# A change to a kernel

A Trainium2 kernel in raw Bass. Each change is traced through the code before it is run; then its result is given, and at the end why.

## The inputs

From the reference program:

~~~python
kernel_name = 'mk_adaln_attn_ffn_d1_seqx_r8_04c0f9'
~~~

The reference program's inputs, by name, type and shape:

~~~text
x: float32 [8, 128, 128]
itok_B_0_63: int32 [8]
condB_zX: float32 [8]
condB_zY: float32 [8]
condB_zR: float32 [8]
L0_cond_W: float32 [64, 128, 128]
L0_cond_b: float32 [64, 128]
L0_attn_Wq: float32 [128, 128]
L0_attn_bq: float32 [128]
L0_attn_Wk: float32 [128, 128]
L0_attn_bk: float32 [128]
L0_attn_Wv: float32 [128, 128]
L0_attn_bv: float32 [128]
L0_attn_Wo: float32 [128, 128]
L0_attn_bo: float32 [128]
L0_attn_Wq_lsr: float32 [16, 8, 32]
L0_attn_Wk_lsr: float32 [16, 8, 32]
L0_ffn_Wg: float32 [128, 8]
L0_ffn_W1: float32 [8, 128, 256]
L0_ffn_W2: float32 [8, 128, 256]
L0_ffn_W3: float32 [8, 256, 128]
~~~

## The kernel

This version passes the check below. Parts that the changes do not touch are left out, as marked.

~~~python
import concourse.bass as bass
from concourse import mybir
from contextlib import ExitStack
def adaln_attention_reaction_moe(
    nc: bass.Bass,
    x: bass.AP,
    category: bass.AP,
    coef_x: bass.AP,
    coef_y: bass.AP,
    coef_r: bass.AP,
    cond_w: bass.AP,
    cond_b: bass.AP,
# ... lines 13 to 27 left out
):
# ... lines 29 to 36 left out
    B, T, D = x.shape
    CATS = cond_w.shape[0]
    H, DH, RANK = wq_lsr.shape
    E, _, HID = w1.shape
    PAIRS = B // 2
    HALF = B // 2
    QR = 4
    QC = H // QR
    STEPS = 2 * B
    TOPK = 2
    SCALE = float(RANK) ** -0.5
    MASKED = -1e30
# ... lines 49 to 57 left out
    NOWHERE = 1 << 20
# ... lines 59 to 66 left out
    with ctx:
        def sb(name, shape, dt=F32):
            return ctx.enter_context(nc.sbuf_tensor(name, shape, dt))
        def pb(name, n=512):
            return ctx.enter_context(nc.psum_tensor(name, [128, n], F32))
        def sem(name):
            return ctx.enter_context(nc.semaphore(name))
        x_nat = sb("x_nat", [T, B, D])
        cond_w_sb = sb("cond_w_sb", [D, B, D])
        cond_b_sb = sb("cond_b_sb", [CATS, D])
        proj_w = sb("proj_w", [128, 3, D])
        wk_nat = sb("wk_nat", [128, D])
        lsr_nat = sb("lsr_nat", [128, 2, RANK])
        cols_in = sb("cols_in", [128, 3])
        bo_rows = sb("bo_rows", [T, D])
# ... lines 82 to 85 left out
        w12_nat = sb("w12_nat", [D, E, 2, HID])
        w3_sb = sb("w3_sb", [128, E, 2, D])
# ... lines 88 to 95 stand in the diff
        part_i = sb("part_i", [CATS, 1], I32)
        part_f = sb("part_f", [CATS, 1])
        expert_i = sb("expert_i", [T, 4, E], I32)
        expert_f = sb("expert_f", [T, 4, E])
# ... lines 100 to 113 left out
        proj_wT = sb("proj_wT", [D, 3, 128])
        lsrT = sb("lsrT", [RANK, 2, 128])
# ... lines 116 to 122 stand in the diff
        cond_bias = sb("cond_bias", [D, B])
        w12_hi = sb("w12_hi", [D, E, 2 * HID], F32R)
        w12_lo = sb("w12_lo", [D, E, 2 * HID], F32R)
        coef = sb("coef", [T, 2, B])
        xT = sb("xT", [D, B, T])
        hT = sb("hT", [D, B, T])
# ... lines 129 to 134 stand in the diff
        probs = sb("probs", [T, 3, 2 * QC, T])
        probsT = sb("probsT", [T, 2, 2 * QC, T])
# ... lines 137 to 194 left out
        partial = xT[:, 0:HALF, :]
        result = x_nat
# ... lines 197 to 199 left out
        ps_s = [pb("ps_s0", 1024), pb("ps_s1", 1024)]
        ps_t = pb("ps_t", 1024)
        ps_m = pb("ps_m")
        ps_u = pb("ps_u")
# ... lines 204 to 211 stand in the diff
        in_cols = sem("in_cols")
        in_rows = sem("in_rows")
# ... lines 214 to 219 left out
        c_causal = sem("c_causal")
        c_heads = sem("c_heads")
        c_slots = sem("c_slots")
        c_stencil = sem("c_stencil")
        c_iota = sem("c_iota")
        c_zero = sem("c_zero")
# ... lines 226 to 231 left out
        proj_tr = sem("proj_tr")
        proj_cp = sem("proj_cp")
        wo_tr = sem("wo_tr")
        wo_cp = sem("wo_cp")
        lsr_tr = sem("lsr_tr")
        lsr_cp = sem("lsr_cp")
# ... lines 238 to 243 stand in the diff
        onehot_done = sem("onehot_done")
        cb_mm = sem("cb_mm")
        cb_cp = sem("cb_cp")
# ... lines 247 to 251 left out
        xT_cp = [sem("xT_cp0"), sem("xT_cp1")]
        hT_mm = sem("hT_mm")
        hT_cp = sem("hT_cp")
        q_mm = sem("q_mm")
# ... lines 256 to 261 stand in the diff
        bv_mm = sem("bv_mm")
        bias_done = sem("bias_done")
# ... lines 264 to 321 left out
        def s_bank(n, i):
            return ps_s[n % 2][:, 512 * i:512 * i + 512]
# ... lines 324 to 352 left out
        def batches(u):
# ... lines 354 to 378 left out
        def _(sp):
# ... lines 380 to 393 left out
            sp.dma_start(x_nat[:, HALF:B, :], x[HALF:B].rearrange("b t d -> t b d")).then_inc(in_x[1], 16)
# ... lines 395 to 401 left out
            sp.dma_start(sorted_du.rearrange("(c k r) w -> c k (r w)", c=PARTS, r=16),
                         blank_rows.rearrange("(c k r) w -> c k (r w)", c=1, r=16)
                         .to_broadcast([PARTS, PART // 16, 16 * PAY])).then_inc(fill_out, 16)
# ... lines 405 to 427 left out
        def _(pool):
            pool.memset(ident[:, :], 0.0).then_inc(c_id, 1)
            pool.wait_ge(c_id, 1)
# ... lines 431 to 442 stand in the diff
                               base=0, pattern=[[-DH, QR], [-32, QC]], channel_multiplier=1).then_inc(c_heads, 1)
# ... lines 444 to 467 stand in the diff
                        [(0, T, 0, -2.0), (0, T, 1, 1.0), (0, T, -1, 1.0), (0, 1, -1, 2.0), (T - 1, 1, 2 - T, 2.0)]):
                    pool.wait_ge(c_stencil, n + 1)
                    cells = stencil[:, first:first + size]
                    pool.affine_select(out=cells, in_=cells, compare_op=ALU.not_equal, fill=value,
                                       base=base, pattern=[[-1, size]], channel_multiplier=1).then_inc(c_stencil, 1)
            def empty_rows():
                pool.memset(blank, 0.0).then_inc(c_fill, 1)
                pool.wait_ge(c_fill, 1)
                pool.iota(blank[:, :, D:D + 1].bitcast(I32).rearrange("p j a -> p (j a)"), pattern=[[0, PART // BLANK_P]],
                          base=NOWHERE, channel_multiplier=0).then_inc(c_fill, 1)
            def routing_constants():
# ... lines 479 to 484 left out
                pool.iota(base_i[:, :], pattern=[[REGION, E]], base=0, channel_multiplier=0).then_inc(c_route, 1)
                pool.iota(off_i[:, :, :], pattern=[[T * 32, HALF], [0, E]], base=0, channel_multiplier=0).then_inc(c_route, 1)
                pool.iota(order_i[:, :, :], pattern=[[E, HALF], [1, E]], base=0, channel_multiplier=0).then_inc(c_route, 1)
                pool.iota(starts_i[:, :, :], pattern=[[0, E], [T, B - 1]], base=T, channel_multiplier=0).then_inc(c_route, 1)
                pool.iota(tile_i[:, :, :], pattern=[[1, MORE], [0, E]], base=0, channel_multiplier=0).then_inc(c_route, 1)
                pool.wait_ge(c_route, 2)
                pool.affine_select(out=before_b[:, :], in_=before_b[:, :], compare_op=ALU.is_gt, fill=0.0,
                                   base=0, pattern=[[1, T]], channel_multiplier=-1).then_inc(c_route, 1)
                pool.affine_select(out=upto[:, :, :], in_=upto[:, :, :], compare_op=ALU.is_ge, fill=0.0,
                                   base=0, pattern=[[1, E], [-1, E]], channel_multiplier=0).then_inc(c_route, 1)
# ... lines 495 to 500 left out
                for k in range(TOPK):
                    pool.iota(pay[:, :, k, D:D + 1].bitcast(I32).rearrange("t b a -> t (b a)"),
                              pattern=[[TOPK * T, B]], base=k, channel_multiplier=TOPK).then_inc(c_lines, 1)
            def add_output_bias(half):
                pool.wait_ge(in_x[half], 16)
                part = slice(HALF * half, HALF * half + HALF)
                pool.tensor_tensor(xbo_all[:, part, :], x_nat[:, part, :],
                                   bo_rows[:, :].rearrange("t (a d) -> t a d", a=1).to_broadcast([T, HALF, D]),
                                   ALU.add).then_inc(xbo_done, 1)
            def split_w12(q):
# ... lines 511 to 518 left out
                for e, i in pieces:
# ... lines 520 to 529 stand in the diff
                sides, reacts, reacts_x, _ = terms(u)
# ... lines 531 to 534 left out
                for i, b in enumerate(range(here.start, here.stop)):
                    last = pool.tensor_scalar(reacts[:, i, :], x1[:, b, 1:D + 1], coef[:, 0, b:b + 1],
                                              coef[:, 1, b:b + 1], ALU.mult, ALU.add)
                last.then_inc(react_done, 1)
                pool.wait_ge(x1_edges, u + 1)
                pool.tensor_tensor(sides, x1[:, here, 0:D], x1[:, here, 2:D + 2], ALU.add).then_inc(side_done, 1)
                pool.wait_ge(react_done, u + 1)
                pool.tensor_tensor(reacts_x, reacts, x1[:, here, 1:D + 1], ALU.mult).then_inc(rx_done, 1)
            def repeat_du(u):
                pool.wait_ge(du_done, u + 1)
                pool.tensor_copy(pay[:, batches(u), 1, 0:D], pay[:, batches(u), 0, 0:D]).then_inc(pay_du, 1)
# ... lines 546 to 562 left out
            def return_tile(t):
                pool.wait_ge(y_cp, t + 1)
                pool.indirect_dma_start(
# ... lines 566 to 578 stand in the diff
            split_w12(2)
# ... lines 580 to 599 left out
        def _(act):
# ... lines 601 to 608 stand in the diff
                act.dma_start(cond_w_sb[:, b, :], cond_w[bass.ds(cat, 1), :, :].rearrange("a d h -> (a d) h"))\
                   .then_inc(in_cond_w[b], 16)
            def copy_q(half):
                bank = ps_u[:, :] if half else ps_s[0][:, 512:1024]
                act.wait_ge(q_mm, half + 1)
# ... lines 614 to 625 stand in the diff
                    act.wait_ge(invT_mm, b // 2)
                nc.scalar.activation(inv_rep[:, b % 2, :].rearrange("i (h d) -> i h d", d=DH),
                                     inv_sum[:, b, :].rearrange("i (h a) -> i h a", a=1).to_broadcast([T, H, DH]), ACT.Copy)\
                    .then_inc(inv_spread, 1)
            def copy_probsT_half(n, i):
                act.wait_ge(pT_done, 2 * n + 1 + i)
                act.wait_ge(av_done, n - 1)
                nc.scalar.activation(probsT[:, n % 2, QC * i:QC * i + QC, :],
                                     ps_t[:, 512 * i:512 * i + 512].rearrange("j (c i) -> j c i", c=QC), ACT.Copy)\
                    .then_inc(pT_cp[i], 1)
            def first_residual(u):
                act.wait_ge(o_done, u + 1)
                nc.scalar.activation(x1[:, batches(u), 1:D + 1], tail_bank(u)[:, 0:T].rearrange("t (b d) -> t b d", b=1),
                                     ACT.Copy).then_inc(x1_done, 1)
            def repeat_du(u):
# ... lines 641 to 649 stand in the diff
                    bank.rearrange("j (n r d) -> j n r d", r=QR, d=DH), ACT.Copy).then_inc(v_cp, 1)
            def exps(n, first, end):
                b, z = n // 2, n % 2
                for i in range(first, end):
# ... lines 654 to 658 left out
                    last = nc.scalar.activation(probs[:, n % 3, i, :], ps_s[z][:, T * i:T * i + T], ACT.Exp,
                                                bias=neg_max[:, z, i:i + 1], accum_out=row_sum[:, b, h:h + 1])
# ... lines 661 to 678 left out
            def tanh_gap(p):
# ... lines 680 to 682 left out
                nc.scalar.activation(gap_t[:, :], gap[:, :], ACT.Tanh, scale=0.5).then_inc(gap_tanh, 1)
            def round_x(g):
# ... lines 685 to 688 left out
                nc.scalar.activation(duT_hi[:, g % 2, 0:n, :],
                                     turned_x_bank(g)[:, 0:T * n].rearrange("d (n s) -> d n s", n=n),
                                     ACT.Copy).then_inc(x_hi, 1)
            def tanh_tile(t):
# ... lines 693 to 695 left out
                nc.scalar.activation(tanh_u[:, t % 2, :], uv_bank(t)[:, 0:HID], ACT.Tanh, scale=0.5)\
                    .then_inc(tanh_done, 1)
            def copy_turned(t):
# ... lines 699 to 701 left out
                nc.scalar.activation(hiddenT[:, t % 2, :, :], turn_bank(t).rearrange("h (c s) -> h c s", c=2), ACT.Copy)\
                    .then_inc(turn_cp, 1)
            def weigh_tile(t):
# ... lines 705 to 724 stand in the diff
                    copy_v(1)
# ... lines 726 to 730 left out
                if n % 4 == 3:
# ... lines 732 to 737 stand in the diff
            copy_invT(3)
# ... lines 739 to 774 left out
        def _(dve):
            def row_max(n, i):
                dve.wait_ge(s_done, n + 1)
                nc.vector.tensor_reduce(neg_max[:, n % 2, QC * i:QC * i + QC],
                                        s_bank(n, i).rearrange("i (c j) -> i c j", c=QC), AX, ALU.max, negate=True)\
                    .then_inc(max_done, 1)
            def copy_probsT_half(n, i):
# ... lines 782 to 784 left out
                nc.vector.tensor_copy(probsT[:, n % 2, QC * i:QC * i + QC, :],
                                      ps_t[:, 512 * i:512 * i + 512].rearrange("j (c i) -> j c i", c=QC)).then_inc(pT_cp[i], 1)
            def slots():
                dve.wait_ge(k_mm, 1)
                for i in range(QC):
# ... lines 790 to 799 stand in the diff
                part = slice(HALF * half, HALF * half + HALF)
                nc.vector.tensor_tensor(hT[:, part, :], bank.rearrange("d (b t) -> d b t", b=HALF),
                                        cond_bias[:, part].rearrange("d (b a) -> d b a", a=1)
                                        .to_broadcast([D, HALF, T]), ALU.add).then_inc(hT_cp, 1)
# ... lines 804 to 806 left out
            def norm_y(u):
                here = slots_of(u)
                dve.wait_ge(av_done, 2 * batches(u).stop)
# ... lines 810 to 812 left out
                nc.vector.tensor_tensor(yT[:, here, :],
                                        ps_m[:, T * here.start:T * here.stop].rearrange("h (b i) -> h b i", i=T),
                                        invT[:, here, :], ALU.mult).then_inc(yT_cp, 1)
            def first_residual(u):
# ... lines 817 to 819 left out
                nc.vector.tensor_tensor(x1[:, here, 1:D + 1], tail_bank(u)[:, 0:T * n].rearrange("t (b d) -> t b d", b=n),
                                        xbo_all[:, here, :], ALU.add).then_inc(x1_done, 1)
# ... lines 822 to 837 left out
            def rank_experts(p):
# ... lines 839 to 850 left out
                last.then_inc(index_done, 1)
# ... lines 852 to 857 stand in the diff
            def find_places(p):
                dve.wait_ge(pos_mm, p + 1)
                if p % 2:
                    nc.vector.tensor_reduce(count[:, p // 2, :],
                                            choice_bank(p)[0:1, 4 * E:12 * E].rearrange("a (m e) -> a e m", e=E),
                                            AX, ALU.add).then_inc(count_cp, 1)
                nc.vector.tensor_tensor(place[:, :, :], choice_bank(p)[:, 0:4 * E].rearrange("t (m e) -> t m e", e=E),
                                        chosen_b[:, p, :, :], ALU.mult).then_inc(place_mul, 1)
                dve.wait_ge(place_mul, p + 1)
                nc.vector.tensor_reduce(place_f[:, :], place[:, :, :], AX, ALU.add).then_inc(place_sum, 1)
                dve.wait_ge(place_sum, p + 1)
                nc.vector.tensor_copy(place_i[:, p, :], place_f[:, :]).then_inc(placed, 1)
            def rate_tiles():
                dve.wait_ge(count_cp, 1)
                dve.wait_ge(c_route_f, 5)
                nc.vector.scalar_tensor_tensor(over[:, :, :], count[:, 0:1, :].to_broadcast([1, HALF, E]), 32.0,
                                               off_f[:, :, :], ALU.mult, ALU.subtract).then_inc(table_step, 1)
# ... lines 875 to 883 left out
            def tabulate_first():
# ... lines 885 to 892 left out
                nc.vector.scalar_tensor_tensor(row_tab[:, 0:FIRST], best_f[:, :], float(T // E), far[:, :],
                                               ALU.mult, ALU.add).then_inc(rows_known, 1)
# ... lines 895 to 932 left out
            def tabulate_more():
# ... lines 934 to 936 left out
                nc.vector.tensor_tensor(passed[:, :, 0:E], tile_f[:, :, :],
                                        last_tile[:, :].rearrange("a (i e) -> a i e", i=1).to_broadcast([1, MORE, E]),
                                        ALU.is_ge).then_inc(table_step, 1)
                dve.wait_ge(table_step, 20)
                nc.vector.tensor_reduce(n_passed[:, :], passed[:, :, 0:E], AX, ALU.add).then_inc(table_step, 1)
                nc.vector.tensor_tensor(gone[:, :, :], passed[:, :, :],
                                        step_on[:, :].rearrange("a (i e) -> a i e", i=1).to_broadcast([1, MORE, E + 1]),
                                        ALU.mult).then_inc(table_step, 1)
            def tabulate_last():
# ... lines 946 to 949 left out
                nc.vector.tensor_reduce(rows_gone[:, :], gone[:, :, :], AX, ALU.add).then_inc(table_step, 1)
                dve.wait_ge(table_step, 23)
                nc.vector.scalar_tensor_tensor(row_tab[:, FIRST + E:TILES], tile_f[:, :, 0], float(T), rows_gone[:, :],
                                               ALU.mult, ALU.add).then_inc(rows_known, 1)
# ... lines 954 to 959 left out
            def silu(t):
                dve.wait_ge(tanh_done, t + 1)
                nc.vector.scalar_tensor_tensor(silu_u[:, t % 2, :], tanh_u[:, t % 2, :], 1.0, uv_bank(t)[:, 0:HID],
                                               ALU.add, ALU.mult).then_inc(silu_done, 1)
            def gate_hidden(t):
# ... lines 965 to 967 left out
                nc.vector.tensor_tensor(hidden[:, t % 2, :], silu_u[:, t % 2, :], uv_bank(t)[:, HID:2 * HID], ALU.mult)\
                    .then_inc(hid_done, 1)
            def add_lines(p):
                b = 2 * (p % 2)
                dve.wait_ge(line_in[p], 16)
                nc.vector.tensor_tensor(partial[:, b:b + 2, :], x1[:, 2 * p:2 * p + 2, 1:D + 1],
                                        line[:, b:b + 2, 0, :], ALU.add).then_inc(part_done, 1)
# ... lines 975 to 990 stand in the diff
            nc.vector.tensor_copy(lsrT[:, :, :], ps_s[1][0:RANK, 512:768].rearrange("r (i h) -> r i h", i=2))\
                .then_inc(lsr_cp, 1)
# ... lines 993 to 1002 stand in the diff
                fold[:, :].rearrange("k (h d) -> k h d", h=H), ps_t[:, 0:128].rearrange("k (h d) -> k h d", h=H), SCALE,
                head_rows[:, :, :].rearrange("k x (y a) -> k (x y) a", a=1).to_broadcast([128, H, DH]), ALU.mult, ALU.mult).then_inc(fold_cp, 1)
            dve.wait_ge(cb_mm, 1)
# ... lines 1006 to 1027 stand in the diff
                nc.vector.scalar_tensor_tensor(coef[:, 1, :], coef_rows[:, 0, :], -2.0, coef_rows[:, 2, :],
                                               ALU.mult, ALU.add).then_inc(coef_done, 1)
            for m in range(STEPS):
# ... lines 1031 to 1035 left out
                    rank_experts((m - 10) // 4)
                row_max(m, 0)
# ... lines 1038 to 1050 stand in the diff
                    invert_sums((m - 4) // 2 + 1)
                if m % 4 == 0 and m >= 8:
# ... lines 1053 to 1107 left out
        @block.tensor
        def _(pe):
# ... lines 1110 to 1118 stand in the diff
                bank = ps_u[:, :] if half else ps_s[1][:, 512:1024]
                for b in range(HALF):
# ... lines 1121 to 1127 stand in the diff
                mm(bank, proj_wT[:, 0, :], hT[:, HALF * half:HALF * half + HALF, :],
                   start=True, stop=True).then_inc(q_mm, 1)
# ... lines 1130 to 1138 stand in the diff
                last.then_inc(v_mm, 1)
            def scores(n):
# ... lines 1141 to 1160 stand in the diff
                    last = mm(s_bank(n, i), qT[tile, b, :], k_slot[tile, b, :, :],
                              start=False, stop=True, skip_group_check=True)
                last.then_inc(s_done, 1)
# ... lines 1164 to 1170 stand in the diff
                    for c in range(QC * i, QC * i + QC):
                        last = nc.tensor.transpose(ps_t[:, T * c:T * c + T], probs[:, n % 3, c, :], ident[:, :])
                    last.then_inc(pT_done, 1)
            def weigh_values(n):
# ... lines 1175 to 1177 left out
                if n % (2 * HALF) == 0:
                    pe.wait_ge(v_cp, n // (2 * HALF) + 1)
# ... lines 1180 to 1190 left out
            def transpose_inverses(u):
                pe.wait_ge(inv_spread, batches(u).stop)
# ... lines 1193 to 1227 left out
            def positions(p):
# ... lines 1229 to 1231 left out
                bank = choice_bank(p)
# ... lines 1233 to 1270 left out
            def expert_up(t, e):
# ... lines 1272 to 1288 left out
                mm(uv_bank(t), duT_lo[:, g % 2, j, :], w_hi, start=False, stop=True).then_inc(uv_done, 1)
            def turn_hidden(t):
# ... lines 1291 to 1297 left out
                for c in range(2):
                    last = nc.tensor.transpose(turn_bank(t)[:, T * c:T * c + T], hidden[:, t % 2, 128 * c:128 * c + 128],
                                               ident[:, :])
                last.then_inc(turned, 1)
            def expert_down(t, e):
# ... lines 1303 to 1305 left out
                for c in range(2):
                    last = mm(y_bank, hiddenT[:, t % 2, c, :],
                              w3_sb[:, of_expert(e), c, :].rearrange("h a d -> h (a d)"), start=c == 0, stop=c == 1)
                last.then_inc(y_done, 1)
            def keep_busy(n, bank):
                for _ in range(n):
# ... lines 1312 to 1368 stand in the diff
                    pe.wait_ge(bias_done, 1)
                if m == 6:
                    project_v(1)
                if m == 7:
                    pe.wait_ge(v_cp, 2)
# ... lines 1374 to 1379 left out
                if m % 4 == 2 and m >= 10:
                    if m == 10:
                        pe.wait_ge(c_route, 13)
# ... lines 1383 to 1389 stand in the diff
                    transpose_probs(m - 2)
                if m >= 3:
# ... lines 1392 to 1473 left out
~~~

## The check

Each version is built for the chip and then run in the instruction-level simulator with its race detector on. The run must end, and the outputs must be finite and agree with the reference within bounds. A version can fail by a data race, a semaphore race, a deadlock, NaN or inf, wrong values, a read of memory that it has not written, or a refusal by the build. The simulator fills memory that was never written with NaN and refuses most reads of bytes that still belong to an earlier tile.

## Change 1, to the kernel above

~~~diff
--- before.py
+++ after.py
@@ -88,8 +88,8 @@
         ident = sb("ident", [128, 128])
         ident_q = sb("ident_q", [128, 128])
         ident_b = sb("ident_b", [128, 128], BF16)
-        causal_b = sb("causal_b", [T, QC, T], BF16)
-        causal_r = sb("causal_r", [T, QC, T], BF16)
+        causal_b = sb("causal_b", [T, 1, T], BF16)
+        causal_r = sb("causal_r", [T, 1, T], BF16)
         head_rows = sb("head_rows", [128, QR, QC])
         slot_rows = sb("slot_rows", [128, QC])
         stencil = sb("stencil", [T, T])
@@ -116,7 +116,6 @@
         fold = sb("fold", [128, 128])
         wkT = sb("wkT", [D, 128])
         bk_fold = sb("bk_fold", [128, 1])
-        bk_slot = sb("bk_slot", [128, QC])
         bq_slot = sb("bq_slot", [128, 1])
         cat_f = sb("cat_f", [CATS, B])
         onehot = sb("onehot", [CATS, B])
@@ -129,6 +128,7 @@
         qT = sb("qT", [128, B, T])
         k_slot = sb("k_slot", [128, B, QC, T])
         k_raw = sb("k_raw", [128, HALF, T])
+        k_raw_1 = sb("k_raw_1", [128, 2, T])
         v_pad = sb("v_pad", [T, B * QC, 160])
         xbo_all = sb("xbo_all", [T, B, D])
         neg_max = sb("neg_max", [T, 2, 2 * QC])
@@ -204,8 +204,11 @@
         in_x = [sem("in_x0"), sem("in_x1")]
         in_cat = sem("in_cat")
         in_cond_w = [sem(f"in_cond_w{b}") for b in range(B)]
+        in_cats = sem("in_cats")
         in_cond_b = sem("in_cond_b")
-        in_proj = sem("in_proj")
+        in_wq = sem("in_wq")
+        in_wv = sem("in_wv")
+        in_bv = sem("in_bv")
         in_wo = sem("in_wo")
         in_wk = sem("in_wk")
         in_lsr = sem("in_lsr")
@@ -238,6 +241,7 @@
         fold_mm = sem("fold_mm")
         fold_cp = sem("fold_cp")
         wk_mm = sem("wk_mm")
+        cols_mm = sem("cols_mm")
         wk_cp = sem("wk_cp")
         cols_cp = sem("cols_cp")
         cast_done = sem("cast_done")
@@ -256,6 +260,7 @@
         q_cp = sem("q_cp")
         k_mm = sem("k_mm")
         k_low = sem("k_low")
+        k_copied = sem("k_copied")
         k_high = sem("k_high")
         v_mm = sem("v_mm")
         v_cp = sem("v_cp")
@@ -431,12 +436,9 @@
             pool.affine_select(out=ident[:, :], in_=ident[:, :], compare_op=ALU.not_equal, fill=1.0,
                                base=0, pattern=[[-1, 128]], channel_multiplier=1).then_inc(c_id, 1)
             pool.dma_start(cat_i[:, :], category.rearrange("(a b) -> a b", a=1).to_broadcast([CATS, B]))\
-                .then_inc(in_cond_b, 16)
+                .then_inc(in_cats, 16)
             pool.dma_start(cond_b_sb[:, :], cond_b).then_inc(in_cond_b, 16)
             pool.iota(part_i[:, :], pattern=[[0, 1]], base=0, channel_multiplier=1).then_inc(c_iota, 1)
-            pool.iota(expert_i[:, :, :], pattern=[[0, 4], [1, E]], base=0, channel_multiplier=0).then_inc(c_iota, 1)
-            for i, v in enumerate((bk, bq, bv)):
-                pool.dma_start(cols_in[:, i:i + 1], v.rearrange("(p a) -> p a", a=1)).then_inc(in_cols, 16)
             pool.memset(head_rows[:, :, :], 1.0).then_inc(c_heads, 1)
             pool.wait_ge(c_heads, 1)
             pool.affine_select(out=head_rows[:, :, :], in_=head_rows[:, :, :], compare_op=ALU.is_ge, fill=0.0,
@@ -444,24 +446,28 @@
             pool.wait_ge(c_heads, 2)
             pool.affine_select(out=head_rows[:, :, :], in_=head_rows[:, :, :], compare_op=ALU.is_ge, fill=0.0,
                                base=DH - 1, pattern=[[DH, QR], [32, QC]], channel_multiplier=-1).then_inc(c_heads, 1)
+            for i, v in enumerate((bk, bq)):
+                pool.dma_start(cols_in[:, i:i + 1], v.rearrange("(p a) -> p a", a=1)).then_inc(in_cols, 16)
             pool.memset(causal_b[:, :, :], 0.0).then_inc(c_causal, 1)
             pool.wait_ge(c_causal, 1)
-            pool.affine_select(out=causal_b[:, :, :], in_=causal_b[:, :, :], compare_op=ALU.is_ge, fill=MASKED,
-                               base=0, pattern=[[0, QC], [-1, T]], channel_multiplier=1).then_inc(c_causal, 1)
+            pool.affine_select(out=causal_b[:, 0, :], in_=causal_b[:, 0, :], compare_op=ALU.is_ge, fill=MASKED,
+                               base=0, pattern=[[-1, T]], channel_multiplier=1).then_inc(c_causal, 1)
             pool.memset(causal_r[:, :, :], 0.0).then_inc(c_causal, 1)
             pool.wait_ge(c_causal, 3)
-            pool.affine_select(out=causal_r[:, :, :], in_=causal_r[:, :, :], compare_op=ALU.is_ge, fill=MASKED,
-                               base=-32, pattern=[[0, QC], [-1, T]], channel_multiplier=1).then_inc(c_causal, 1)
+            pool.affine_select(out=causal_r[:, 0, :], in_=causal_r[:, 0, :], compare_op=ALU.is_ge, fill=MASKED,
+                               base=-32, pattern=[[-1, T]], channel_multiplier=1).then_inc(c_causal, 1)
             pool.wait_ge(c_causal, 4)
             pool.memset(causal_r[0:32, :, :], 0.0).then_inc(c_causal, 1)
             pool.wait_ge(c_causal, 5)
-            pool.affine_select(out=causal_r[0:32, :, :], in_=causal_r[0:32, :, :], compare_op=ALU.is_ge, fill=MASKED,
-                               base=T - 32, pattern=[[0, QC], [-1, T]], channel_multiplier=1).then_inc(c_causal, 1)
+            pool.affine_select(out=causal_r[0:32, 0, :], in_=causal_r[0:32, 0, :], compare_op=ALU.is_ge, fill=MASKED,
+                               base=T - 32, pattern=[[-1, T]], channel_multiplier=1).then_inc(c_causal, 1)
+            pool.dma_start(cols_in[:, 2:3], bv.rearrange("(p a) -> p a", a=1)).then_inc(in_bv, 16)
             pool.dma_start(bo_rows[:, :], bo.rearrange("(a d) -> a d", a=1).to_broadcast([T, D])).then_inc(in_rows, 16)
             for i, v in enumerate((coef_x, coef_y, coef_r)):
                 pool.dma_start(coef_rows[:, i, :], v.rearrange("(a b) -> a b", a=1).to_broadcast([T, B]))\
                     .then_inc(in_coef, 16)
             pool.dma_start(w_gate_sb[:, :], w_gate).then_inc(in_gate, 16)
+            pool.iota(expert_i[:, :, :], pattern=[[0, 4], [1, E]], base=0, channel_multiplier=0).then_inc(c_iota, 1)
             def second_difference():
                 pool.memset(stencil[:, :], 0.0).then_inc(c_stencil, 1)
                 for n, (first, size, base, value) in enumerate(
@@ -520,10 +526,13 @@
                     last = pool.tensor_tensor(w12_lo[:, e, HID * i:HID * i + HID], w12_nat[:, e, i, :],
                                               w12_hi[:, e, HID * i:HID * i + HID].bitcast(F32), ALU.subtract)
                 last.then_inc(lo_done, 1)
-            def late_slots():
-                pool.wait_ge(k_low, 2)
+            def slots(half):
+                batches, raw = (slice(HALF, B), k_raw) if half else (slice(2, HALF), k_raw_1)
+                pool.wait_ge(k_copied, half + 1)
+                if not half:
+                    pool.wait_ge(c_slots, 1)
                 for i in range(QC):
-                    last = pool.tensor_scalar(k_slot[:, HALF:B, i, :], k_raw[:, :, :], slot_rows[:, i:i + 1], None, ALU.mult)
+                    last = pool.tensor_scalar(k_slot[:, batches, i, :], raw[:, :, :], slot_rows[:, i:i + 1], None, ALU.mult)
                 last.then_inc(k_high, 1)
             def channel_terms(u):
                 here = batches(u)
@@ -566,13 +575,14 @@
                     out=y_lines, out_offset=bass.IndirectOffsetOnAxis(
                         ap=x_tile(t)[:, D:D + 1].bitcast(I32), axis=0),
                     in_=y_tile(t), in_offset=None, bounds_check=LINES - 1, oob_is_err=False).then_inc(y_out[0 if t < FIRST + E else 1], 16)
+            empty_rows()
+            slots(0)
             second_difference()
-            empty_rows()
             routing_constants()
             pool.wait_ge(bias_done, 1)
             add_output_bias(0)
+            slots(1)
             split_w12(0)
-            late_slots()
             split_w12(1)
             add_output_bias(1)
             channel_terms(0)
@@ -601,8 +611,6 @@
             for i, w in enumerate((wq_lsr, wk_lsr)):
                 act.dma_start(lsr_nat[:, i, :], w.rearrange("h d r -> (h d) r")).then_inc(in_lsr, 16)
             act.dma_start(wk_nat[:, :], wk).then_inc(in_wk, 16)
-            act.dma_start(proj_w[:, 0, :], wq).then_inc(in_proj, 16)
-            act.dma_start(proj_w[:, 1, :], wv).then_inc(in_proj, 16)
             act.wait_ge(in_cat, 16)
             for b in range(2, HALF):
                 cat = act.value_load(cat_row[0:1, b:b + 1], min_val=0, max_val=CATS - 1)
@@ -614,12 +622,6 @@
                 nc.scalar.activation(qT[:, HALF * half:HALF * half + HALF, :],
                                      bank.rearrange("h (b t) -> h b t", b=HALF), ACT.Identity,
                                      bias=bq_slot[:, 0:1]).then_inc(q_cp, 1)
-            def slots():
-                act.wait_ge(k_mm, 2)
-                for i in range(QC):
-                    last = nc.scalar.activation(k_slot[:, 2:HALF, i, :], ps_t[:, 0:256].rearrange("h (b t) -> h b t", t=T),
-                                                ACT.Identity, bias=bk_slot[:, i:i + 1], scale=slot_rows[:, i:i + 1])
-                last.then_inc(k_high, 1)
             def spread_inverses(b):
                 act.wait_ge(inv_done, b + 1)
                 if b >= 2:
@@ -641,9 +643,9 @@
                 act.wait_ge(du_done, u + 1)
                 nc.scalar.activation(pay[:, batches(u), 1, 0:D], pay[:, batches(u), 0, 0:D], ACT.Copy).then_inc(pay_du, 1)
             def copy_v(half):
-                bank = ps_u[:, :] if half else ps_s[1][:, 0:512]
+                bank = ps_u[:, :] if half else ps_t[:, 512:1024]
                 act.wait_ge(v_mm, half + 1)
-                act.wait_ge(c_zero, 1)
+                act.wait_ge(c_zero, half + 1)
                 first = HALF * QC * half
                 nc.scalar.activation(
                     v_pad[:, first:first + HALF * QC, :].rearrange("j n (r x) -> j n r x", x=32 + DH)[:, :, :, 0:DH],
@@ -705,20 +707,19 @@
                 act.wait_ge(y_done, t + 1)
                 nc.scalar.activation(y_tile(t), y_bank, ACT.Copy, scale=x_tile(t)[:, D + 1:D + 2])\
                     .then_inc(y_cp, 1)
+            act.dma_start(proj_w[:, 0, :], wq).then_inc(in_wq, 16)
+            act.dma_start(proj_w[:, 1, :], wv).then_inc(in_wv, 16)
             act.dma_start(proj_w[:, 2, :], wo).then_inc(in_wo, 16)
             act.wait_ge(c_id, 2)
             nc.scalar.activation(ident_b[:, :], ident[:, :], ACT.Copy).then_inc(c_id, 1)
             act.wait_ge(xT_mm, 2)
-            nc.scalar.activation(xT[:, HALF:B, :], ps_s[0][:, 512:1024].rearrange("d (b t) -> d b t", b=HALF), ACT.Copy)\
+            nc.scalar.activation(xT[:, HALF:B, :], ps_u[:, :].rearrange("d (b t) -> d b t", b=HALF), ACT.Copy)\
                 .then_inc(xT_cp[1], 1)
-            act.wait_ge(cols_cp, 2)
-            act.wait_ge(c_slots, 1)
+            act.wait_ge(cols_cp, 1)
             copy_q(0)
-            slots()
-            copy_v(0)
             for n in range(STEPS):
                 if n == 1:
-                    copy_q(1)
+                    copy_v(0)
                 if n == 5:
                     copy_invT(0)
                 if n == 6:
@@ -732,6 +733,8 @@
                     spread_inverses((n - 3) // 2)
                 if n % 4 == 0 and n >= 4:
                     spread_inverses((n - 4) // 2 + 1)
+                if n == 2:
+                    copy_q(1)
                 if n >= 2 and second_half_by_act(n - 2):
                     copy_probsT_half(n - 2, 1)
                 exps(n, QC, 2 * QC)
@@ -790,10 +793,14 @@
                     last = nc.vector.tensor_scalar(k_slot[:, 0:2, i, :], ps_s[0][:, 0:256].rearrange("h (b t) -> h b t", t=T),
                                                    bk_fold[:, 0:1], slot_rows[:, i:i + 1], ALU.add, ALU.mult)
                 last.then_inc(k_low, 1)
-            def late_keys():
-                dve.wait_ge(k_mm, 3)
-                nc.vector.tensor_scalar(k_raw[:, :, :], ps_u[:, :].rearrange("h (b t) -> h b t", t=T), bk_fold[:, 0:1],
-                                        None, ALU.add).then_inc(k_low, 1)
+            def copy_keys(half):
+                raw, bank = (k_raw, ps_u[:, :]) if half else (k_raw_1, ps_t[:, 0:256])
+                dve.wait_ge(k_mm, half + 2)
+                nc.vector.tensor_scalar(raw[:, :, :], bank.rearrange("h (b t) -> h b t", t=T), bk_fold[:, 0:1],
+                                        None, ALU.add).then_inc(k_copied, 1)
+            def empty_values(half):
+                first = HALF * QC * half
+                nc.vector.memset(v_pad[:, first:first + HALF * QC, :], 0.0).then_inc(c_zero, 1)
             def bias_h(half):
                 bank = ps_u[:, :] if half else ps_s[1][:, 512:1024]
                 dve.wait_ge(hT_mm, half + 1)
@@ -852,6 +859,7 @@
                 dve.wait_ge(index_done, p + 1)
                 nc.vector.tensor_copy(top_f[:, :, :], top_i[:, :, 0:2]).then_inc(index_f, 1)
                 dve.wait_ge(index_f, p + 1)
+                dve.wait_ge(cast_done, 3)
                 nc.vector.tensor_tensor(chosen_b[:, p, :, :], expert_f[:, :, :],
                                         top_f[:, :, :].rearrange("t b (k a) -> t (b k) a", a=1)
                                         .to_broadcast([T, 4, E]), ALU.is_equal).then_inc(chosen_done, 1)
@@ -975,16 +983,15 @@
                 dve.wait_ge(part_done, p + 1)
                 nc.vector.tensor_tensor(result[:, 2 * p:2 * p + 2, :], partial[:, b:b + 2, :],
                                         line[:, b:b + 2, 1, :], ALU.add).then_inc(res_done, 1)
-            nc.vector.memset(v_pad[:, :, :], 0.0).then_inc(c_zero, 1)
             dve.wait_ge(c_id, 2)
             nc.vector.tensor_copy(ident_q[:, :].rearrange("k (x y d) -> k y x d", x=QR, y=QC),
                                   ident[:, :].rearrange("k (y x d) -> k y x d", x=QR, y=QC)).then_inc(c_id_q, 1)
-            dve.wait_ge(in_cond_b, 32)
-            dve.wait_ge(c_iota, 2)
+            empty_values(0)
+            dve.wait_ge(c_iota, 1)
+            nc.vector.tensor_copy(part_f[:, :], part_i[:, :]).then_inc(cast_done, 1)
+            dve.wait_ge(in_cats, 16)
             nc.vector.tensor_copy(cat_f[:, :], cat_i[:, :]).then_inc(cast_done, 1)
-            nc.vector.tensor_copy(part_f[:, :], part_i[:, :]).then_inc(cast_done, 1)
-            nc.vector.tensor_copy(expert_f[:, :, :], expert_i[:, :, :]).then_inc(cast_done, 1)
-            dve.wait_ge(cast_done, 3)
+            dve.wait_ge(cast_done, 2)
             nc.vector.tensor_scalar(onehot[:, :], cat_f[:, :], part_f[:, 0:1], None, ALU.is_equal)\
                 .then_inc(onehot_done, 1)
             dve.wait_ge(lsr_tr, 1)
@@ -993,10 +1000,6 @@
             dve.wait_ge(xT_mm, 1)
             nc.vector.tensor_copy(xT[:, 0:HALF, :], ps_s[0][:, 0:512].rearrange("d (b t) -> d b t", b=HALF))\
                 .then_inc(xT_cp[0], 1)
-            dve.wait_ge(proj_tr, 1)
-            nc.vector.tensor_copy(proj_wT[:, 0, :].rearrange("d (x y e) -> d y x e", x=QR, y=QC),
-                                  ps_s[1][:, 0:128].rearrange("d (y x e) -> d y x e", x=QR, y=QC)).then_inc(proj_cp, 1)
-            nc.vector.tensor_copy(proj_wT[:, 1, :], ps_s[1][:, 128:256]).then_inc(proj_cp, 1)
             dve.wait_ge(fold_mm, 1)
             dve.wait_ge(c_heads, 3)
             nc.vector.scalar_tensor_tensor(
@@ -1006,22 +1009,26 @@
             nc.vector.tensor_copy(cond_bias[:, :], ps_m[:, 0:B]).then_inc(cb_cp, 1)
             nc.vector.tensor_reduce(slot_rows[:, :], head_rows[:, :, :], AX, ALU.add)\
                 .then_inc(c_slots, 1)
+            dve.wait_ge(wk_mm, 1)
+            nc.vector.tensor_copy(wkT[:, :], ps_t[:, 512:640]).then_inc(wk_cp, 1)
             dve.wait_ge(cb_cp, 1)
             bias_h(0)
-            dve.wait_ge(wk_mm, 1)
-            nc.vector.tensor_copy(wkT[:, :], ps_t[:, 512:640]).then_inc(wk_cp, 1)
-            nc.vector.tensor_copy(bk_fold[:, :], ps_t[:, 640:641]).then_inc(wk_cp, 1)
-            nc.vector.tensor_copy(bq_slot[:, :], ps_t[:, 641:642]).then_inc(cols_cp, 1)
+            dve.wait_ge(proj_tr, 1)
+            nc.vector.tensor_copy(proj_wT[:, 0, :].rearrange("d (x y e) -> d y x e", x=QR, y=QC),
+                                  ps_u[:, 0:128].rearrange("d (y x e) -> d y x e", x=QR, y=QC)).then_inc(proj_cp, 1)
+            dve.wait_ge(cols_mm, 1)
+            nc.vector.tensor_copy(bk_fold[:, :], ps_m[:, 8:9]).then_inc(wk_cp, 1)
+            nc.vector.tensor_copy(bq_slot[:, :], ps_m[:, 9:10]).then_inc(cols_cp, 1)
             dve.wait_ge(c_slots, 1)
             dve.wait_ge(wk_cp, 2)
-            nc.vector.tensor_scalar(bk_slot[:, :], slot_rows[:, :], bk_fold[:, 0:1], None, ALU.mult).then_inc(cols_cp, 1)
             slots()
+            copy_keys(0)
             dve.wait_ge(wo_tr, 1)
-            nc.vector.tensor_copy(proj_wT[:, 2, :], ps_m[:, 128:256]).then_inc(wo_cp, 1)
+            nc.vector.tensor_copy(proj_wT[:, 1:3, :], ps_m[:, 128:384].rearrange("d (i h) -> d i h", i=2)).then_inc(wo_cp, 1)
             def add_bias():
                 dve.wait_ge(bv_mm, 1)
                 dve.wait_ge(in_rows, 16)
-                nc.vector.tensor_tensor(bo_rows[:, :], bo_rows[:, :], ps_m[:, 256:384], ALU.add).then_inc(bias_done, 1)
+                nc.vector.tensor_tensor(bo_rows[:, :], bo_rows[:, :], ps_m[:, 384:512], ALU.add).then_inc(bias_done, 1)
             def prepare_coefficients():
                 dve.wait_ge(in_coef, 48)
                 nc.vector.tensor_scalar(coef[:, 0, :], coef_rows[:, 2, :], -1.0, None, ALU.mult).then_inc(coef_done, 1)
@@ -1038,13 +1045,15 @@
                 if m % 4 == 2 and m >= 10:
                     find_places((m - 10) // 4)
                 row_max(m, 1)
-                if m == 0:
+                if m == 1:
                     bias_h(1)
                     add_bias()
-                if m == 1:
+                    empty_values(1)
+                    dve.wait_ge(c_iota, 2)
+                    nc.vector.tensor_copy(expert_f[:, :, :], expert_i[:, :, :]).then_inc(cast_done, 1)
                     prepare_coefficients()
-                if m == 2:
-                    late_keys()
+                if m == 4:
+                    copy_keys(1)
                 if m % 4 == 3 and m >= 7:
                     first_residual((m - 7) // 4)
                 if m % 4 == 0 and m >= 4:
@@ -1110,9 +1119,9 @@
             mm = nc.tensor.matmul
             def transpose_x(half):
                 pe.wait_ge(in_x[half], 16)
+                bank = ps_u if half else ps_s[0]
                 for b in range(HALF):
-                    last = nc.tensor.transpose(ps_s[0][:, 512 * half + T * b:512 * half + T * b + T],
-                                               x_nat[:, HALF * half + b, :], ident[:, :])
+                    last = nc.tensor.transpose(bank[:, T * b:T * b + T], x_nat[:, HALF * half + b, :], ident[:, :])
                 last.then_inc(xT_mm, 1)
             def condition(half):
                 pe.wait_ge(xT_cp[half], 1)
@@ -1121,7 +1130,13 @@
                     pe.wait_ge(in_cond_w[HALF * half + b], 16)
                     last = mm(bank[:, T * b:T * b + T], cond_w_sb[:, HALF * half + b, :],
                               xT[:, HALF * half + b, :], start=True, stop=True)
+                    if half == 0 and b == 0:
+                        fold_keys()
                 last.then_inc(hT_mm, 1)
+            def fold_keys():
+                pe.wait_ge(fold_cp, 1)
+                pe.wait_ge(in_wk, 16)
+                mm(ps_t[:, 512:640], wk_nat[:, :], fold[:, :], start=True, stop=True).then_inc(wk_mm, 1)
             def project_q(half):
                 pe.wait_ge(hT_cp, half + 1)
                 bank = ps_u[:, :] if half else ps_s[0][:, 512:1024]
@@ -1130,9 +1145,12 @@
             def project_k(first, n, bank):
                 mm(bank, wkT[:, :], hT[:, first:first + n, :], start=True, stop=True).then_inc(k_mm, 1)
             def project_v(half):
-                bank = ps_u[:, :] if half else ps_s[1][:, 0:512]
+                bank = ps_u[:, :] if half else ps_t[:, 512:1024]
                 if half:
                     pe.wait_ge(pair_cp, invT_copied(0))
+                else:
+                    pe.wait_ge(wk_cp, 1)
+                    pe.wait_ge(wo_cp, 1)
                 for b in range(HALF):
                     last = mm(bank[:, D * b:D * b + D], hT[:, HALF * half + b, :], proj_wT[:, 1, :],
                               start=True, stop=True)
@@ -1141,20 +1159,22 @@
                 b, z = n // 2, n % 2
                 if n in (0, 2 * HALF):
                     pe.wait_ge(q_cp, n // (2 * HALF) + 1)
-                    pe.wait_ge(k_low, n // (2 * HALF) + 1)
+                if n == 0:
+                    pe.wait_ge(k_low, 1)
                 if n == HALF:
                     pe.wait_ge(k_high, 1)
                 if n == 2 * HALF:
                     pe.wait_ge(k_high, 2)
                 if n == 1:
-                    pe.wait_ge(v_cp, 1)
                     pe.wait_ge(hT_cp, 1)
+                    pe.wait_ge(lsr_cp, 1)
                 if n >= 2:
                     pe.wait_ge(exp_done, n - 1)
                 for c in range(4):
                     for i, mask in enumerate((causal_b, causal_r)):
                         r = 32 * ((c + i) % 4)
-                        mm(s_bank(n, i)[32 * c:32 * c + 32, :], ident_b[r:r + 32, r:r + 32], mask[r:r + 32, :, :],
+                        mm(s_bank(n, i)[32 * c:32 * c + 32, :], ident_b[r:r + 32, r:r + 32],
+                           mask[r:r + 32, :, :].to_broadcast([32, QC, T]),
                            start=True, stop=False, skip_group_check=True)
                 for i in range(2):
                     tile = slice(32 * (2 * z + i), 32 * (2 * z + i) + 32)
@@ -1164,7 +1184,8 @@
             def transpose_probs(n):
                 pe.wait_ge(exp_done, n + 1)
                 if n == 0:
-                    pe.wait_ge(k_high, 1)
+                    pe.wait_ge(k_copied, 1)
+                    pe.wait_ge(v_cp, 1)
                 for i in range(2):
                     if n:
                         pe.wait_ge(pT_cp[i], n)
@@ -1312,57 +1333,58 @@
                     nc.tensor.transpose(bank[:, 0:128], ident[:, :], ident[:, :])
             late_bank = ps_s[1][:, 768:1024]
             pe.wait_ge(c_id, 2)
-            keep_busy(18, ps_u)
+            keep_busy(14, ps_u)
             pe.wait_ge(in_lsr, 32)
             for i in range(2):
                 last = nc.tensor.transpose(ps_s[1][0:RANK, 512 + 128 * i:640 + 128 * i], lsr_nat[:, i, :], ident[:, :])
             last.then_inc(lsr_tr, 1)
             transpose_x(0)
-            keep_busy(4, ps_u)
+            keep_busy(2, ps_u)
             pe.wait_ge(lsr_cp, 1)
             mm(ps_t[:, 0:128], lsrT[:, 1, :], lsrT[:, 0, :].rearrange("r (y x d) -> r x y d", x=QR, y=QC), start=True, stop=True).then_inc(fold_mm, 1)
-            pe.wait_ge(in_proj, 32)
-            for i in range(2):
-                last = nc.tensor.transpose(ps_s[1][:, 128 * i:128 * i + 128], proj_w[:, i, :], ident[:, :])
-            last.then_inc(proj_tr, 1)
-            transpose_x(1)
             pe.wait_ge(onehot_done, 1)
+            pe.wait_ge(in_cond_b, 16)
             mm(ps_m[:, 0:B], cond_b_sb[:, :], onehot[:, :], start=True, stop=True).then_inc(cb_mm, 1)
-            keep_busy(2, ps_u)
+            keep_busy(3, ps_u)
             condition(0)
-            pe.wait_ge(fold_cp, 1)
-            pe.wait_ge(in_wk, 16)
-            pe.wait_ge(in_cols, 48)
+            pe.wait_ge(in_wq, 16)
+            nc.tensor.transpose(ps_u[:, 0:128], proj_w[:, 0, :], ident[:, :]).then_inc(proj_tr, 1)
+            pe.wait_ge(in_cols, 32)
             pe.wait_ge(c_id_q, 1)
-            mm(ps_t[:, 512:640], wk_nat[:, :], fold[:, :], start=True, stop=True)
-            mm(ps_t[:, 640:641], fold[:, :], cols_in[:, 0:1], start=True, stop=True)
-            mm(ps_t[:, 641:642], ident_q[:, :], cols_in[:, 1:2],
-               start=True, stop=True).then_inc(wk_mm, 1)
-            keep_busy(6, ps_u)
-            pe.wait_ge(wk_cp, 2)
+            pe.wait_ge(cb_cp, 1)
+            mm(ps_m[:, 8:9], fold[:, :], cols_in[:, 0:1], start=True, stop=True)
+            mm(ps_m[:, 9:10], ident_q[:, :], cols_in[:, 1:2],
+               start=True, stop=True).then_inc(cols_mm, 1)
+            pe.wait_ge(wk_cp, 1)
             pe.wait_ge(hT_cp, 1)
+            pe.wait_ge(xT_cp[0], 1)
             project_k(0, 2, ps_s[0][:, 0:256])
-            pe.wait_ge(proj_cp, 2)
-            pe.wait_ge(cb_cp, 1)
-            pe.wait_ge(xT_cp[1], 1)
+            pe.wait_ge(proj_cp, 1)
             project_q(0)
             project_k(2, 2, ps_t[:, 0:256])
-            project_v(0)
+            pe.wait_ge(wk_cp, 2)
+            pe.wait_ge(cols_cp, 1)
+            pe.wait_ge(in_wv, 16)
+            nc.tensor.transpose(ps_m[:, 128:256], proj_w[:, 1, :], ident[:, :])
             pe.wait_ge(in_wo, 16)
-            nc.tensor.transpose(ps_m[:, 128:256], proj_w[:, 2, :], ident[:, :]).then_inc(wo_tr, 1)
+            nc.tensor.transpose(ps_m[:, 256:384], proj_w[:, 2, :], ident[:, :]).then_inc(wo_tr, 1)
+            pe.wait_ge(proj_cp, 1)
+            transpose_x(1)
             pe.wait_ge(c_id, 3)
             pe.wait_ge(c_causal, 6)
             experts = {}
             for m in range(STEPS):
                 scores(m)
-                if m == 0:
+                if m == 1:
+                    project_v(0)
                     condition(1)
                     pe.wait_ge(wo_cp, 1)
-                    mm(ps_m[:, 256:384], cols_in[:, 2:3].to_broadcast([D, T]), proj_wT[:, 2, :],
+                    pe.wait_ge(in_bv, 16)
+                    mm(ps_m[:, 384:512], cols_in[:, 2:3].to_broadcast([D, T]), proj_wT[:, 2, :],
                        start=True, stop=True).then_inc(bv_mm, 1)
-                if m == 1:
+                if m == 2:
                     project_q(1)
-                if m == 2:
+                if m == 4:
                     pe.wait_ge(q_cp, 2)
                     project_k(HALF, HALF, ps_u[:, :])
                 if m == 3:
@@ -1383,7 +1405,7 @@
                         pe.wait_ge(c_route_f, 1)
                     positions((m - 10) // 4)
                 if m == 5:
-                    pe.wait_ge(k_low, 2)
+                    pe.wait_ge(k_copied, 2)
                 if m % 4 == 1 and m >= 5:
                     transpose_inverses((m - 5) // 4)
                 if m >= 2:
~~~

### Trace

1. The diff in order.
- `causal_b`/`causal_r` shrink to `[T, 1, T]`. `bk_slot` goes and `k_raw_1` comes.
- Semaphores: `in_cats`, `in_wq`, `in_wv`, `in_bv`, `cols_mm`, `k_copied` come; `in_proj` goes.
- Pool: category DMA on `in_cats`; `expert_i` iota later; `cols_in` DMAs split between `in_cols` and `in_bv`; 2-D mask selects; `slots(half)` writes late `k_slot`; new order of tail calls.
- ACT: weight DMAs later; its `slots` goes; x half 1 copied from `ps_u`; `copy_v(0)` from `ps_t[512:1024]` at n=1; `copy_q(1)` at n=2.
- DVE: `copy_keys`, `empty_values`, casts reordered, `wkT`, columns and projection copies moved; `bias_h(1)` at m=1, `copy_keys(1)` at m=4.
- PE: x half 1 in `ps_u`, `fold_keys` inside `condition(0)`, columns in `ps_m[8:10]`, wv and wo in `ps_m[128:384]`, bv product in `ps_m[384:512]`, `project_v(0)` in `ps_t[512:1024]`, broadcast masks, new waits.

2. Shapes. A half of x fills 512 columns with T·HALF, and `project_k(2, 2, ...)` covers batches 2 and 3, so T=128, HALF=4, B=8, QC=4, STEPS=16. Does the mask operand still match? `[32,1,128]` broadcast to `[32,4,128]` gives 512 columns, one bank. The old pattern had step 0 over QC, so all four copies were equal. `c_causal` still counts 1 to 6 and PE waits for 6. Matmul reads a step-0 moving dimension from SBUF. Per partition, 1536 bytes leave the masks and 1024 arrive in `k_raw_1`, so space shrinks.

3. Early counters. `c_iota`: `part_i` gives 1, `expert_i` gives 2. DVE casts `part_i` after 1 and `expert_i` after 2. `cast_done` is 1 for `part_f`, 2 for `cat_f`, 3 for `expert_f`, all by DVE; onehot waits 2, and `chosen_b` waits 3. `cat_i` has `in_cats` 16 alone and `cond_b_sb` has `in_cond_b` 16 alone, waited by PE before `cb_mm`. `in_cols` gets two DMAs and PE waits 32; column 2 has its own wait, `in_bv` 16. No partial DMA count can satisfy any of these.

4. Is there a cycle around `fold_keys`? PE: lsr transposes, `transpose_x(0)`, fold product, cb product, then `condition(0)` b=0, then waits `fold_cp`. DVE: onehot, lsr copy, xT half 0, `fold_cp`, cond_bias, `c_slots`, then waits `wk_mm`. PE gives `wk_mm` after b=0, before `hT_mm`. DVE copies `wkT`, then `bias_h(0)` waits `hT_mm` 1, which PE reaches unaided. Next `proj_tr`, then `cols_mm`, in the same order on PE, whose `cb_cp` is already given. It moves forward.

5. `ps_m`, one bank. DVE reads 0:8 (`cb_cp`) before PE writes 8:10. DVE reads 8 and 9, giving `wk_cp` 2 and `cols_cp` 1; PE waits both before the transposes into 128:384. DVE copies both transposes into `proj_wT[:, 1:3]`; PE waits `wo_cp` before 384:512. `add_bias` reads those; PE waits `bias_done` at m=3, ahead of the m≥3 work. The Trainium skill's PSUM page makes any two engines in one bank and quadrant a collision even at disjoint columns; each pair here has a wait.

6. `ps_u`. keep_busy and the wq transpose are PE writes; DVE reads 0:128 with `proj_cp` 1. `transpose_x(1)` comes after `pe.wait_ge(proj_cp, 1)`. ACT copies it, `xT_cp[1]`; `condition(1)` waits that through `xT_cp[half]`. DVE `bias_h(1)` gives `hT_cp` 2, then `project_q(1)` at m=2. ACT `copy_q(1)` gives `q_cp` 2, waited at m=4 before `project_k(HALF, ...)`. DVE `copy_keys(1)` waits `k_mm` 3 and gives `k_copied` 2, waited at m=5 before the inverse transposes.

7. `ps_t`. Bank 0: fold product, read by DVE with `fold_cp`; keys 2 and 3, written after that wait inside `fold_keys`; DVE reads after `k_mm` 2 and gives `k_copied` 1. Bank 1: wkT read gives `wk_cp` 1; `project_v(0)` waits it; ACT reads and gives `v_cp` 1. `transpose_probs(0)` at m=2 overwrites both banks, after `k_copied` 1 and `v_cp` 1. The suspicion that dropping `k_high` there opens a hole closes, since its former reader in ACT is gone.

8. `ps_s`. Bank 0 of `ps_s[0]`: x half 0 released by `xT_cp[0]`, keys 0 and 1 released by `k_low` 1, waited at `scores(0)`. Bank 1: q, released by `q_cp` 1. `ps_s[1]`: bank 0 now has no early reader; bank 1 held lsr and hT, released by `lsr_cp` 1 and `hT_cp` 1, both waited at n=1.

9. Who writes `k_slot`? Batches 0 and 1: DVE, `k_low` 1, for n=0..3. Batches 2 and 3: Pool `slots(0)` from `k_raw_1`, after `k_copied` 1 and `c_slots` 1, `k_high` 1 awaited at n=4. Batches 4 to 7: `slots(1)` after `k_copied` 2, `k_high` 2 awaited at n=8. Does the local tuple name `batches` break anything? It shadows the helper only inside `slots`, which does not call it. The GPSIMD page of the Trainium skill warns about cross-core reads; these operations stay on their own partitions, and each core finishes its earlier pieces before the last.

10. Can Pool block? Before `slots(0)` it has issued the columns, rows, coefs, gate, `expert_i` and `c_fill`. `k_copied` 1 needs none of the later calls. `slots(1)` needs `bias_done` (DVE m=1) and `k_copied` 2 (m=4), while PE first needs `k_high` 2 at m=8. Routing constants are waited for at m=10. The split consumers are left out.

11. Loop turns. m=1: PE `scores(1)`, `project_v(0)`, `condition(1)`, bv. ACT n=1 `copy_v(0)` needs `v_mm` 1 and `c_zero` 1. DVE m=1 finishes both row maxima, then waits `hT_mm` 2. m=2: `scores(2)` needs `exp_done` 1, then `project_q(1)` needs `hT_cp` 2, then `v_cp` 1. ACT n=2 has `scores(2)` and `q_mm` 2, both issued before PE's `v_cp` wait, which n=1 already met. m=4: `project_k` precedes DVE's `k_mm` 3 wait. No circular wait forms.

12. `v_pad`: slots 0:16 cleared first, slots 16:32 cleared at m=1, disjoint from `copy_v(0)`. `copy_v(1)` waits `c_zero` 2. PE's reads of the zeros follow through `v_cp`. `proj_wT` slice 1 now arrives under `wo_cp`, which `project_v(0)` waits for. `bk_fold` and `bq_slot` are covered by `wk_cp` 2 and `cols_cp` 1.

13. Forecast: no fault met. The riskiest new access is `transpose_probs(0)` overwriting `ps_t`, where values and keys now live, closed by `pe.wait_ge(k_copied, 1)` and `pe.wait_ge(v_cp, 1)`. What remains is the left-out users of the moved names.

Verdict before the run: it passes the check (chance of passing: 86 in 100).

### Result

The version passed the check.

## Why change 1 passed

A near version failed with a semaphore race:

~~~text
SemaphoreRace: PE (I-2027) waits for semaphore $118 in_cols >= 32, which can be met by Pool (I-533) (incremented it to 16), Pool (I-534) (incremented it to 32) and also by Pool (I-534) (incremented it to 32), Pool (I-551) (incremented it to 48): on hardware the wait may pass after either.
~~~

From that version to this one (the hunks that bear on the fault; 3 others are left out):

~~~diff
--- before.py
+++ after.py
@@ -209,4 +209,5 @@
         in_wq = sem("in_wq")
         in_wv = sem("in_wv")
+        in_bv = sem("in_bv")
         in_wo = sem("in_wo")
         in_wk = sem("in_wk")
@@ -450,16 +451,16 @@
             pool.memset(causal_b[:, :, :], 0.0).then_inc(c_causal, 1)
             pool.wait_ge(c_causal, 1)
-            pool.affine_select(out=causal_b[:, :, :], in_=causal_b[:, :, :], compare_op=ALU.is_ge, fill=MASKED,
-                               base=0, pattern=[[0, 1], [-1, T]], channel_multiplier=1).then_inc(c_causal, 1)
+            pool.affine_select(out=causal_b[:, 0, :], in_=causal_b[:, 0, :], compare_op=ALU.is_ge, fill=MASKED,
+                               base=0, pattern=[[-1, T]], channel_multiplier=1).then_inc(c_causal, 1)
             pool.memset(causal_r[:, :, :], 0.0).then_inc(c_causal, 1)
             pool.wait_ge(c_causal, 3)
-            pool.affine_select(out=causal_r[:, :, :], in_=causal_r[:, :, :], compare_op=ALU.is_ge, fill=MASKED,
-                               base=-32, pattern=[[0, 1], [-1, T]], channel_multiplier=1).then_inc(c_causal, 1)
+            pool.affine_select(out=causal_r[:, 0, :], in_=causal_r[:, 0, :], compare_op=ALU.is_ge, fill=MASKED,
+                               base=-32, pattern=[[-1, T]], channel_multiplier=1).then_inc(c_causal, 1)
             pool.wait_ge(c_causal, 4)
             pool.memset(causal_r[0:32, :, :], 0.0).then_inc(c_causal, 1)
             pool.wait_ge(c_causal, 5)
-            pool.affine_select(out=causal_r[0:32, :, :], in_=causal_r[0:32, :, :], compare_op=ALU.is_ge, fill=MASKED,
-                               base=T - 32, pattern=[[0, 1], [-1, T]], channel_multiplier=1).then_inc(c_causal, 1)
-            pool.dma_start(cols_in[:, 2:3], bv.rearrange("(p a) -> p a", a=1)).then_inc(in_cols, 16)
+            pool.affine_select(out=causal_r[0:32, 0, :], in_=causal_r[0:32, 0, :], compare_op=ALU.is_ge, fill=MASKED,
+                               base=T - 32, pattern=[[-1, T]], channel_multiplier=1).then_inc(c_causal, 1)
+            pool.dma_start(cols_in[:, 2:3], bv.rearrange("(p a) -> p a", a=1)).then_inc(in_bv, 16)
             pool.dma_start(bo_rows[:, :], bo.rearrange("(a d) -> a d", a=1).to_broadcast([T, D])).then_inc(in_rows, 16)
             for i, v in enumerate((coef_x, coef_y, coef_r)):
@@ -1351,6 +1352,7 @@
             pe.wait_ge(in_cols, 32)
             pe.wait_ge(c_id_q, 1)
-            mm(ps_u[:, 128:129], fold[:, :], cols_in[:, 0:1], start=True, stop=True)
-            mm(ps_u[:, 129:130], ident_q[:, :], cols_in[:, 1:2],
+            pe.wait_ge(cb_cp, 1)
+            mm(ps_m[:, 8:9], fold[:, :], cols_in[:, 0:1], start=True, stop=True)
+            mm(ps_m[:, 9:10], ident_q[:, :], cols_in[:, 1:2],
                start=True, stop=True).then_inc(cols_mm, 1)
             pe.wait_ge(wk_cp, 1)
@@ -1379,5 +1380,5 @@
                     condition(1)
                     pe.wait_ge(wo_cp, 1)
-                    pe.wait_ge(in_cols, 48)
+                    pe.wait_ge(in_bv, 16)
                     mm(ps_m[:, 384:512], cols_in[:, 2:3].to_broadcast([D, T]), proj_wT[:, 2, :],
                        start=True, stop=True).then_inc(bv_mm, 1)
~~~

The easiest break is the split of `cols_in`. The key and query columns must land before PE uses them, while the `bv` column is loaded later.

Here `in_cols` gets increments from two DMAs only, and `pe.wait_ge(in_cols, 32)` equals their total. The third load has its own semaphore, `in_bv`, with `pe.wait_ge(in_bv, 16)` before the product that reads `cols_in[:, 2:3]`.

The near version put that third load on `in_cols`, keeping the wait for 32 and adding one for 48. Its message says the wait for 32 can be met by Pool I-533 with I-534, or by I-534 with I-551. I-551 is likely the `bv` load, and the first two likely `bk` and `bq`. Then 32 does not prove that `bk` has landed. The message gives the deciding rule. The Trainium skill's DMA page agrees: DMAs complete out of order, and those in flight on one semaphore can fill each other's count. The kernel before the change also put three loads on `in_cols`, but waited for all 48.

The other reused places have waits: `cb_cp` before `ps_m[:, 8:10]` is written, `wk_cp` 2 and `cols_cp` 1 before `ps_m[:, 128:384]`, and `k_copied` 1 with `v_cp` 1 before `transpose_probs(0)` overwrites `ps_t`. Chip behaviour: not run.

The trace in hindsight. The forecast was right. Step 3 decided it: `in_cols` gets two DMAs of 16 and PE waits 32, with column 2 on `in_bv`, so no partial count passes. Steps 5 to 8 close the reused PSUM banks, and step 9 the move of `k_slot` batches 2 and 3 to Pool. Steps 10 and 13 leave the users in left-out lines open, and the pass settles that doubt for the simulator only. Step 13 ranked the `ps_t` overwrite as riskiest; the near version's run shows that the column counts were a place that did break.

To carry over. When a group of DMAs on one semaphore is split so that an early wait needs only some of them, check that no later DMA increments that semaphore unless it is ordered after the early wait or after the increments that the wait counts. A full count proves that the chosen loads landed only if no other increment can fill it.
